# Reordered drain of the attention/GCN pipeline: earlier LSTM gate matmuls, chain 1's first LSTM step pulled into phase 1, last two residual adds moved to VectorE

A Trainium2 kernel in raw Bass, reviewed for correctness before it was run.

## The reference

~~~python
import numpy as np
import jax
import jax.numpy as jnp
def _softmax(x, axis=-1):
    return jax.nn.softmax(x, axis=axis)
def _gelu(x):
    return jax.nn.gelu(x, approximate=True)
def _silu(x):
    return jax.nn.silu(x)
def _sigmoid(x):
    return jax.nn.sigmoid(x)
def _layernorm(x, axis=-1, eps=1e-05):
    m = jnp.mean(x, axis=axis, keepdims=True)
    v = jnp.var(x, axis=axis, keepdims=True)
    return (x - m) / jnp.sqrt(v + eps)
def _scatter_add(tgt, idx, src, axis=0):
    return tgt.at[idx].add(src)
def _segment_sum(src, seg, n):
    return jax.ops.segment_sum(src, seg, n)
kernel_name = 'mk_adj_resnorm_d2_adj_r2_3d3980'
def setup_inputs(seed: int=0):
    np.random.seed(seed)
    _w = jnp.asarray
    def _rec_inputs():
        import jax
        import jax.numpy as jnp
        _gk = jax.random.key(seed)
        x = -0.0005207 + 1.001 * jax.random.normal(jax.random.fold_in(_gk, 1), (64, 128, 128), jnp.float32)
        _a = jax.random.bernoulli(jax.random.fold_in(_gk, 2), 0.015625, (128, 128))
        _a = jnp.logical_or(_a, jnp.eye(128, dtype=bool))
        _af = _a.astype(jnp.float32)
        adj = _af
        return (x, adj)
    x, adj = _rec_inputs()
    def _L0_gnn_setup():
        import jax, jax.numpy as jnp
        import numpy as np
        B, N, IN_DIM, OUT_DIM, H = (2, 2048, 128, 128, 4)
        HEAD_DIM = OUT_DIM // H
        EDGE_P = 0.01
        key = jax.random.key(seed)
        k1, k2, k3 = jax.random.split(key, 3)
        h = jax.random.normal(k1, (B, N, IN_DIM), dtype=jnp.float32)
        W = jax.random.normal(k2, (IN_DIM, 3 * OUT_DIM), dtype=jnp.float32) / np.sqrt(IN_DIM)
        adj = (jax.random.uniform(k3, (N, N)) < EDGE_P).astype(jnp.float32)
        adj = jnp.maximum(adj, jnp.eye(N, dtype=jnp.float32))
        return {'h': h, 'W': W, 'adj': adj}
    _L0_gnn_all = _L0_gnn_setup()
    _L0_gnn_in = {k: v for k, v in _L0_gnn_all.items() if k in ('W',)}
    del _L0_gnn_all
    def _L1_gnn_setup():
        import jax, jax.numpy as jnp
        import numpy as np
        B, T, D, H = (64, 1024, 128, 128)
        MAX_SKIP = 4
        def _lstm_last(Wih, Whh, bih, bhh, xs):
            N, _, Hd = xs.shape
            bias = bih + bhh
            def step(carry, x_t):
                h, c = carry
                g = x_t @ Wih.T + h @ Whh.T + bias
                i, f, gg, o = jnp.split(g, 4, axis=-1)
                c = jax.nn.sigmoid(f) * c + jax.nn.sigmoid(i) * jnp.tanh(gg)
                h = jax.nn.sigmoid(o) * jnp.tanh(c)
                return ((h, c), None)
            init = (jnp.zeros((N, Hd), xs.dtype), jnp.zeros((N, Hd), xs.dtype))
            (h_last, _), _ = jax.lax.scan(step, init, jnp.swapaxes(xs, 0, 1))
            return h_last
        key = jax.random.key(seed)
        ks = jax.random.split(key, 8)
        s = 0.05
        x = jax.random.normal(ks[0], (B, T, D), jnp.float32)
        adj = jax.random.uniform(ks[1], (T, T), jnp.float32) / T
        Wg0 = jax.random.normal(ks[2], (D, H), jnp.float32) * s
        bg0 = jnp.zeros((H,), jnp.float32)
        Wg1 = jax.random.normal(ks[3], (H, H), jnp.float32) * s
        bg1 = jnp.zeros((H,), jnp.float32)
        Wih = jax.random.normal(ks[4], (MAX_SKIP, 4 * H, H), jnp.float32) * s
        Whh = jax.random.normal(ks[5], (MAX_SKIP, 4 * H, H), jnp.float32) * s
        bih = jax.random.normal(ks[6], (MAX_SKIP, 4 * H), jnp.float32) * s
        bhh = jax.random.normal(ks[7], (MAX_SKIP, 4 * H), jnp.float32) * s
        return dict(x=x, adj=adj, Wg0=Wg0, bg0=bg0, Wg1=Wg1, bg1=bg1, Wih=Wih, Whh=Whh, bih=bih, bhh=bhh)
    _L1_gnn_all = _L1_gnn_setup()
    _L1_gnn_in = {k: v for k, v in _L1_gnn_all.items() if k in ('Wg0', 'bg0', 'Wg1', 'bg1', 'Wih', 'Whh', 'bih', 'bhh')}
    del _L1_gnn_all
    return {'x': x, 'adj': adj, 'L0_gnn_W': _L0_gnn_in['W'], 'L1_gnn_Wg0': _L1_gnn_in['Wg0'], 'L1_gnn_bg0': _L1_gnn_in['bg0'], 'L1_gnn_Wg1': _L1_gnn_in['Wg1'], 'L1_gnn_bg1': _L1_gnn_in['bg1'], 'L1_gnn_Wih': _L1_gnn_in['Wih'], 'L1_gnn_Whh': _L1_gnn_in['Whh'], 'L1_gnn_bih': _L1_gnn_in['bih'], 'L1_gnn_bhh': _L1_gnn_in['bhh']}
def reference(x, adj, L0_gnn_W, L1_gnn_Wg0, L1_gnn_bg0, L1_gnn_Wg1, L1_gnn_bg1, L1_gnn_Wih, L1_gnn_Whh, L1_gnn_bih, L1_gnn_bhh):
    import jax
    import jax.numpy as jnp
    def _L0_gnn_ref(h, W, adj):
        import jax, jax.numpy as jnp
        import numpy as np
        B, N, IN_DIM, OUT_DIM, H = (2, 2048, 128, 128, 4)
        HEAD_DIM = OUT_DIM // H
        EDGE_P = 0.01
        Bn, Nn, _ = h.shape
        qkv = h @ W
        qkv = qkv.reshape(Bn, Nn, 3, H, HEAD_DIM).transpose(2, 0, 3, 1, 4)
        q, k, v = (qkv[0], qkv[1], qkv[2])
        mask = jnp.where(adj == 0, -jnp.inf, 0.0)
        scores = jnp.einsum('bhid,bhjd->bhij', q, k) / np.sqrt(HEAD_DIM) + mask
        attn = jax.nn.softmax(scores, axis=-1)
        out = jnp.einsum('bhij,bhjd->bhid', attn, v)
        return out.transpose(0, 2, 1, 3).reshape(Bn, Nn, OUT_DIM)
    def _L1_gnn_ref(x, adj, Wg0, bg0, Wg1, bg1, Wih, Whh, bih, bhh):
        import jax, jax.numpy as jnp
        import numpy as np
        B, T, D, H = (64, 1024, 128, 128)
        MAX_SKIP = 4
        def _lstm_last(Wih, Whh, bih, bhh, xs):
            N, _, Hd = xs.shape
            bias = bih + bhh
            def step(carry, x_t):
                h, c = carry
                g = x_t @ Wih.T + h @ Whh.T + bias
                i, f, gg, o = jnp.split(g, 4, axis=-1)
                c = jax.nn.sigmoid(f) * c + jax.nn.sigmoid(i) * jnp.tanh(gg)
                h = jax.nn.sigmoid(o) * jnp.tanh(c)
                return ((h, c), None)
            init = (jnp.zeros((N, Hd), xs.dtype), jnp.zeros((N, Hd), xs.dtype))
            (h_last, _), _ = jax.lax.scan(step, init, jnp.swapaxes(xs, 0, 1))
            return h_last
        h = jax.nn.relu(jnp.einsum('ts,bsh->bth', adj, x @ Wg0 + bg0))
        h = jax.nn.relu(jnp.einsum('ts,bsh->bth', adj, h @ Wg1 + bg1))
        Bv, Tv, Hd = h.shape
        for p in range(1, MAX_SKIP + 1):
            nw = Tv // p
            wins = h[:, :nw * p, :].reshape(Bv * nw, p, Hd)
            last = _lstm_last(Wih[p - 1], Whh[p - 1], bih[p - 1], bhh[p - 1], wins)
            idx = jnp.arange(nw) * p + (p - 1)
            h = h.at[:, idx, :].set(last.reshape(Bv, nw, Hd))
        return h
    x = _layernorm(x + _L0_gnn_ref(x, L0_gnn_W, adj), axis=-1)
    x = _layernorm(x + _L1_gnn_ref(x, adj, L1_gnn_Wg0, L1_gnn_bg0, L1_gnn_Wg1, L1_gnn_bg1, L1_gnn_Wih, L1_gnn_Whh, L1_gnn_bih, L1_gnn_bhh), axis=-1)
    return x
_drawn_inputs = setup_inputs
def setup_inputs(seed=0):
    import zlib
    import numpy as np
    out = dict(_drawn_inputs(seed))
    spreads = {'L1_gnn_bg0': (0.0, 0.58), 'L1_gnn_bg1': (0.0, 0.573)}
    factors = {'L1_gnn_Whh': 8.0, 'L1_gnn_bih': 2.875, 'L1_gnn_bhh': 2.926}
    for name, (base, spread) in spreads.items():
        noise = np.random.default_rng([zlib.crc32(name.encode()), seed]).standard_normal(out[name].shape)
        drawn = base * np.exp(spread * noise) if base else spread * noise
        out[name] = jnp.asarray(drawn.astype(out[name].dtype))
    for name, factor in factors.items():
        out[name] = (out[name] * factor).astype(out[name].dtype)
    return out
~~~

## The kernel before

This version passed the check below.

Parts that the change does not touch are left out, as marked.

~~~python
from contextlib import ExitStack
import concourse.bass as bass
from concourse import mybir
F32 = mybir.dt.float32
F32R = mybir.dt.float32r
BF16 = mybir.dt.bfloat16
ALU = mybir.AluOpType
ACT = mybir.ActivationFunctionType
AX = mybir.AxisListType
D = 128
HEADS = 4
HD = D // HEADS
GB = 4
GW = GB * D
EPS = 1e-5
MASKED = -1e30
ATTN_LAG = 4
UNROLL = 4
UB = 8
UW = UB * D
MAX_SKIP = 4
GATE_I, GATE_F, GATE_G, GATE_O = range(4)
BANK = ((4, 2, 6, 7), (3, 1, 5, 0))
def need(eng, sem, n):
    if isinstance(n, int) and n <= 0:
        return
# ... lines 27 to 34 left out
def adjacent_residual_kernel(nc, x_cols, x_rows, adj, adj_t, w_qkv, w_g0, b_g0, w_g1, b_g1,
# ... lines 36 to 40 left out
    with ExitStack() as top:
        def sb(name, shape, dt=F32, ctx=top):
            return ctx.enter_context(nc.sbuf_tensor(name, shape, dt))
        def sem(name):
            return top.enter_context(nc.semaphore(name))
        psum = top.enter_context(nc.psum_tensor("psum", [D, 8, GW], F32))
# ... lines 47 to 61 left out
        with ExitStack() as ctx:
# ... lines 63 to 134 left out
            def holds(it, lag):
                return not isinstance(it, int) or 0 <= it - lag < groups
            def last_with_pv(it):
                return isinstance(it, int) and it == groups + 1
            FIRST_SPLIT = 3
# ... lines 140 to 143 left out
            def iterations(eng, body):
# ... lines 145 to 151 left out
                for it in range(begin + turns * UNROLL, groups + ATTN_LAG):
                    body(it, it % UNROLL)
            def slot_dmas(it, j, lag):
                return (it - j) * 8 + 16 * ((j - lag) // 2)
            def cols(g, width=GW):
                return bass.ds(g * width, width)
            def phase1_sync(sp):
                def body(it, j):
# ... lines 160 to 177 left out
                    if holds(it, 2):
                        need(sp, res_ready, passed)
                        sp.dma_start(xr[:, j % 2], x_rows[:, bass.ds(at2, GW)]).then_inc(xr_in[j % 2], 16)
                sp.dma_start(wq[:], w_qkv).then_inc(wq_in, 16)
                iterations(sp, body)
                for s in x1_kept:
                    sp.wait_ge(s, 16 * (groups // 2))
                sp.wait_ge(w1_in, 16)
            N_CONSTS = 9
            def phase1_tensor(pe):
# ... lines 188 to 207 left out
                def scores(it, j, b):
# ... lines 209 to 217 left out
                    nc.tensor.matmul(bank, q_sb[:, (j + 1) % 2, b * D:(b + 1) * D],
                                     k_sb[(j + 1) % 2][:, :, b * D:(b + 1) * D],
                                     start=False, stop=True).then_inc(score_mm, 1)
                def attention_rows(it, j, drained):
                    g = it - 3
                    pe.wait_ge(ot_ready, g + 1)
                    if not drained:
                        pe.wait_ge(q_ready, it + 1)
                    elif last_with_pv(it - 1):
                        pe.wait_ge(att_ready, g)
                    else:
                        pe.wait_ge(y1_ready, g)
                    for b in range(GB):
                        mm = nc.tensor.transpose(psum[:, 0, b * D:(b + 1) * D],
# ... lines 232 to 241 left out
                def first_layer_y(it, j):
                    g = it - 3
                    pe.wait_ge(x1_ready, g + 1)
                    if not norms(it):
                        pe.wait_ge(y1_ready, g)
                    else:
                        pe.wait_ge(att_ready, g + (2 if last_with_pv(it) else 1))
                    for b in range(GB):
                        mm = nc.tensor.matmul(psum[:, 0, b * D:(b + 1) * D], x1[:, (j + 1) % 2, b * D:(b + 1) * D],
                                              adjt_sb[:], start=True, stop=True)
                    mm.then_inc(y1_mm, 1)
                def first_layer_h(it, j, drained):
                    g = it - 3
                    pe.wait_ge(y1_ready, g + 1)
                    if holds(it, 4):
                        pe.wait_ge(y2_ready, it - 3)
# ... lines 258 to 262 left out
                    mm.then_inc(h1_mm, 1)
                def second_layer_y(it, j, drained):
                    g = it - 4
                    pe.wait_ge(h1_ready, g + 1)
# ... lines 267 to 271 left out
                    mm.then_inc(y2_mm, 1)
                def second_layer_h(it, j, drained):
                    g = it - 4
                    pe.wait_ge(y2_ready, g + 1)
# ... lines 276 to 279 left out
                    nc.tensor.matmul(psum[:, 2, :], wg1[:], y2[:, j % 2, :], start=True, stop=True).then_inc(h2_mm, 1)
                def lstm_product(c, k, gate, bank_read, n):
                    pe.wait_ge(bank_read, n)
                    nc.tensor.matmul(psum[:, BANK[c][gate], :], w_in1[:, gate * D:(gate + 1) * D],
                                     h2_cols[:, cols(UB // GB * c + k)], start=True, stop=True).then_inc(gate_mm[c], 1)
                def body(it, j):
# ... lines 286 to 289 left out
                    if holds(it, 0):
                        pe.wait_ge(xt_in[j % 2], slot_dmas(it, j, 0) + 16)
                        need(pe, *((y1_ready, it - 3) if holds(it, 4) else (q_ready, it)))
                        if isinstance(it, int) and it == FIRST_SPLIT:
# ... lines 294 to 318 left out
                    if holds(it, 4) and not drained_late:
                        second_layer_y(it, j, drained)
                    if holds(it, 2):
                        transposes_of_p(it, j, 1)
# ... lines 323 to 325 left out
                    if holds(it, 4) and not drained_late:
                        second_layer_h(it, j, drained)
                    if holds(it, 2):
                        transposes_of_p(it, j, 2)
                        probs_times_v(it, j, 1)
                    if holds(it, 1):
                        scores(it, j, 3)
                    if last_with_pv(it):
                        pe.wait_ge(w1_in, 16)
                        pe.wait_ge(h2_ready, UB // GB + 1)
                        transposes_of_p(it, j, 3)
                        probs_times_v(it, j, 2)
                        probs_times_v(it, j, 3)
                        attention_rows(it + 1, j + 1, drained)
                        lstm_product(0, 0, GATE_I, shifted, groups * GB)
                    if last_with_pv(it):
                        lstm_product(0, 0, GATE_G, pt_ready, groups * GB)
                    if holds(it, 3) and not drained_late:
                        first_layer_y(it, j)
                    if last_with_pv(it):
                        lstm_product(0, 0, GATE_O, ot_ready, groups)
                    if holds(it, 2) and not last_with_pv(it):
                        transposes_of_p(it, j, 3)
                        probs_times_v(it, j, 2)
                    if holds(it, 3) and not drained_late:
                        first_layer_h(it, j, drained)
                    if drained_late:
                        lstm_product(1, 0, GATE_I, shifted, groups * GB)
                        lstm_product(1, 0, GATE_G, pt_ready, groups * GB)
                        first_layer_y(it, j)
                        second_layer_y(it, j, drained)
                        lstm_product(0, 1, GATE_I, gate_ready[0], 1)
                        first_layer_h(it, j, drained)
                        second_layer_h(it, j, drained)
                        lstm_product(0, 1, GATE_G, gate_ready[0], 2)
                        second_layer_y(it + 1, j + 1, drained)
                        lstm_product(1, 0, GATE_O, y1_ready, groups)
                        second_layer_h(it + 1, j + 1, drained)
                        lstm_product(0, 1, GATE_O, gate_ready[0], 3)
                    if holds(it, 2) and not last_with_pv(it):
                        probs_times_v(it, j, 3)
                pe.wait_ge(wq_in, 16)
                iterations(pe, body)
            def phase1_scalar(act):
                def exps(it, j, b):
                    n = (it - 1) * GB + b
                    act.wait_ge(shifted, n + 1)
                    need(act, pt_mm, n - 7)
                    need(act, den_ready, n - 7)
                    nc.scalar.activation(pr[:, (j + 1) % 2, b, :], sc[:, b % 2, :], ACT.Exp).then_inc(exp_ready, 1)
                def copies_of_pt(it, b):
                    n = (it - 2) * GB + b
                    act.wait_ge(pt_mm, n + 1)
                    need(act, pv_mm, n - 1)
                    nc.scalar.activation(pt[:, b % 2, :], psum[:, 5 + b % 2, :], ACT.Copy).then_inc(pt_ready, 1)
                def copy_of_y2(it, j):
                    act.wait_ge(y2_mm, it - 3)
                    nc.scalar.activation(y2[:, j % 2, :], psum[:, 1, :], ACT.Copy).then_inc(y2_ready, 1)
                def relu_of_h2(it, j):
                    act.wait_ge(h2_added, it - 3)
                    nc.scalar.activation(h2_cols[:, cols(it - 4)], h2a[:, j % 2, :], ACT.Relu).then_inc(h2_ready, 1)
                def store_x1(it, j):
                    act.wait_ge(x1_ready, it - 3)
                    act.dma_start(x1_rows[:, cols(it - 4)], x1[:, j % 2]).then_inc(x1_kept[j % 2], 16)
                def relu_of_h1(it, j):
                    act.wait_ge(h1_added, it - 2)
                    need(act, y2_mm, it - 4)
                    nc.scalar.activation(h1[:, (j + 1) % 2, :], h1a[:, (j + 1) % 2, :], ACT.Relu).then_inc(h1_ready, 1)
                def copy_of_ot(it, j):
                    act.wait_ge(pv_mm, (it - 1) * GB)
                    need(act, ot_rows, it - 3)
                    nc.scalar.activation(ot[:, j % 2, :], psum[:, 7, :], ACT.Copy).then_inc(ot_ready, 1)
                def body(it, j):
                    late = isinstance(it, int) and it >= groups + 2
                    if isinstance(it, int) and it == groups + 3:
                        copy_of_y2(it, j)
                        step_gate(act, 1, 0, 0, 2)
                        relu_of_h2(it, j)
                        return
                    if holds(it, 0):
                        need(act, score_mm, (it - 1) * GB)
                        act.wait_ge(q_mm, it + 1)
                        nc.scalar.activation(q_sb[:, j % 2, :], psum[:, 0, :], ACT.Copy,
                                             scale=float(HD) ** -0.5).then_inc(q_ready, 1)
                        act.wait_ge(k_mm, it + 1)
                        for h in range(HEADS):
                            ins = nc.scalar.activation(k_sb[j % 2][HD * h:HD * h + HD, h, :],
                                                       psum[HD * h:HD * h + HD, 1, :], ACT.Copy)
                        ins.then_inc(k_ready, 1)
                    if holds(it, 2):
# ... lines 416 to 422 left out
                    if holds(it, 1):
                        exps(it, j, 1)
                    if last_with_pv(it):
                        copies_of_pt(it, 2)
                        copies_of_pt(it, 3)
                        copy_of_ot(it, j)
                    if holds(it, 3):
                        g3, s3 = it - 3, (j + 1) % 2
                        need(act, y1_mm, g3 - 1)
                        need(act, x1_kept[s3], slot_dmas(it, j, 3))
                        act.wait_ge(shift_ready, g3 + 1)
                        for b in range(GB):
                            ins = nc.scalar.activation(x1[:, s3, b * D:(b + 1) * D], res[:, s3, b * D:(b + 1) * D],
                                                       ACT.Identity, bias=nmr[:, s3, b:b + 1], scale=rstd[:, s3, b:b + 1])
                        ins.then_inc(x1_ready, 1)
                    if holds(it, 2) and not last_with_pv(it):
                        copies_of_pt(it, 2)
                    if holds(it, 1):
                        exps(it, j, 2)
                    if holds(it, 3):
                        act.wait_ge(y1_mm, it - 2)
                        need(act, h1_mm, it - 4)
                        nc.scalar.activation(y1[:, (j + 1) % 2, :], psum[:, 0, :], ACT.Copy).then_inc(y1_ready, 1)
                    if holds(it, 4) and not norms(it):
                        copy_of_y2(it, j)
                    if holds(it, 2) and not last_with_pv(it):
                        copies_of_pt(it, 3)
                    if late:
                        step_gate(act, 0, 0, 0, 2)
                        relu_of_h1(it, j)
                        step_tanh(act, 0, 0, 0)
                        store_x1(it, j)
                        store_x1(it + 1, j + 1)
                    if holds(it, 4):
                        relu_of_h2(it, j)
                        if not late:
                            store_x1(it, j)
                    if late:
                        step_gate(act, 1, 0, 0, 0)
                        step_gate(act, 1, 0, 0, 1)
                    if last_with_pv(it):
                        act.wait_ge(score_mm, groups * GB)
                        step_gate(act, 0, 0, 0, 0)
                    if holds(it, 1):
                        exps(it, j, 3)
                    if holds(it, 2) and not last_with_pv(it):
                        copy_of_ot(it, j)
                    if holds(it, 3) and not late:
                        relu_of_h1(it, j)
                    if last_with_pv(it):
                        step_gate(act, 0, 0, 0, 1)
                act.wait_ge(k_zeroed, 2)
                iterations(act, body)
            def phase1_vector(dve):
# ... lines 477 to 482 left out
                ins.then_inc(mask_ready, 1)
                nc.vector.tensor_reduce(deg_col[:], adj_sb[:], AX.X, ALU.add).then_inc(setup_dve, 1)
                nc.vector.tensor_tensor(b_lstm[:], b_raw[:, 0], b_raw[:, 1], ALU.add)
                dve.wait_ge(setup_dve, 2)
                nc.vector.tensor_scalar(bias0[:], bg0[:], deg_col[:, 0:1], None, ALU.mult).then_inc(setup_dve, 1)
# ... lines 488 to 500 left out
                def shift(it, j, b):
                    n = (it - 1) * GB + b
                    dve.wait_ge(max_ready, n + 1)
                    need(dve, exp_ready, n - 1)
                    nc.vector.tensor_tensor(sc[:, b % 2, :].rearrange("p (h k) -> p h k", h=HEADS),
                                            psum[:, 3 + b % 2, :].rearrange("p (h k) -> p h k", h=HEADS),
                                            mx[:, b % 2, :].unsqueeze(2).to_broadcast([D, HEADS, D]),
                                            ALU.subtract).then_inc(shifted, 1)
                def sums(it, j, b):
                    n = (it - 1) * GB + b
                    dve.wait_ge(exp_ready, n + 1)
                    nc.vector.tensor_reduce(den[:, (j + 3) % 4, b * HEADS:(b + 1) * HEADS],
                                            pr[:, (j + 1) % 2, b, :].rearrange("p (h k) -> p h k", h=HEADS),
                                            AX.X, ALU.add).then_inc(den_ready, 1)
                def add_h2_bias(it, j):
                    dve.wait_ge(h2_mm, it - 3)
                    need(dve, h2_ready, it - 4)
                    nc.vector.tensor_tensor(h2a[:, j % 2, :].rearrange("p (b t) -> p b t", b=GB),
                                            psum[:, 2, :].rearrange("p (b t) -> p b t", b=GB),
                                            bias1[:].unsqueeze(1).to_broadcast([D, GB, D]),
                                            ALU.add).then_inc(h2_added, 1)
                def scaled_attention(it, j):
                    g3 = it - 3
                    dve.wait_ge(den_ready, (g3 + 1) * GB)
                    nc.vector.reciprocal(rden[:], den[:, (j + 1) % 4, :]).then_inc(rden_ready, 1)
                    dve.wait_ge(rden_ready, g3 + 1)
                    dve.wait_ge(ot_rows, g3 + 1)
                    need(dve, res_ready, g3 - 1)
                    nc.vector.tensor_tensor(att[:, (j + 1) % 2, :].rearrange("p (a d) -> p a d", d=HD),
                                            psum[:, 0, :].rearrange("p (a d) -> p a d", d=HD),
                                            rden[:].unsqueeze(2).to_broadcast([D, GB * HEADS, HD]),
                                            ALU.mult).then_inc(att_ready, 1)
                def statistics(it, j):
                    dve.wait_ge(res_ready, it - 2)
                    for b in range(GB):
                        ins = nc.vector.bn_stats(st6[:, b, :], res[:, (j + 1) % 2, b * D:(b + 1) * D])
                    ins.then_inc(stats_ready, 1)
                def moments(it, j):
                    dve.wait_ge(stats_ready, it - 2)
                    nc.vector.tensor_copy(tick[:, 1:2], tick[:, 0:1])
                    for b in range(GB):
                        ins = nc.vector.bn_aggr(mv[:, (j + 1) % 2, b, :], st6[:, b, :])
                    ins.then_inc(moments_ready, 1)
                def body(it, j):
                    g3 = it - 3
                    if isinstance(it, int) and it == groups + 2:
                        step_cell(dve, 0, 0, 0)
                    if holds(it, 0):
                        dve.wait_ge(v_mm, it + 1)
                        need(dve, pv_mm, (it - 3) * GB)
                        nc.vector.tensor_copy(v_sb[:, j % 4, :], psum[:, 2, :]).then_inc(v_ready, 1)
                    if norms(it):
                        scaled_attention(it, j)
                    if holds(it, 1):
                        max_of(it, j, 0)
                        shift(it, j, 0)
                    if norms(it):
                        statistics(it, j)
                        moments(it, j)
                    if holds(it, 1):
                        max_of(it, j, 1)
                        shift(it, j, 1)
                        sums(it, j, 0)
                        max_of(it, j, 2)
                        sums(it, j, 1)
                        shift(it, j, 2)
                    if holds(it, 4) and norms(it):
                        add_h2_bias(it, j)
                    if last_with_pv(it):
                        scaled_attention(it + 1, j + 1)
                        statistics(it + 1, j + 1)
                        moments(it + 1, j + 1)
                    if holds(it, 1):
                        max_of(it, j, 3)
                        sums(it, j, 2)
                        shift(it, j, 3)
                    if holds(it, 3):
                        dve.wait_ge(h1_mm, g3 + 1)
                        need(dve, h1_ready, g3 - 1)
                        nc.vector.tensor_tensor(h1a[:, (j + 1) % 2, :].rearrange("p (b t) -> p b t", b=GB),
                                                psum[:, 1, :].rearrange("p (b t) -> p b t", b=GB),
                                                bias0[:].unsqueeze(1).to_broadcast([D, GB, D]),
                                                ALU.add).then_inc(h1_added, 1)
                    if holds(it, 4) and not norms(it):
                        add_h2_bias(it, j)
                    if isinstance(it, int) and it == groups + 2:
                        step_h(dve, 0, 0, 0)
                    if holds(it, 1):
                        sums(it, j, 3)
                iterations(dve, body)
            def phase1_gpsimd(pool):
                for k_slot in k_sb:
                    nc.gpsimd.memset(k_slot[:], 0.0).then_inc(k_zeroed, 1)
                nc.gpsimd.memset(minus_half[:], -0.5).then_inc(half_set, 1)
                nc.gpsimd.memset(eps[:], EPS).then_inc(half_set, 1)
                nc.gpsimd.memset(zero[:], 0.0).then_inc(half_set, 1)
                pool.wait_ge(half_set, 3)
                for n in range(6):
                    p, part = n // 2, n % 2
                    pool.wait_ge(w_in[n % 2], 16 * (n // 2 + 1))
                    nc.gpsimd.tensor_copy(w_hi[:, p, part, :], w_raw[:, n % 2, :]).then_inc(w_hi_done, 1)
                    pool.wait_ge(w_hi_done, n + 1)
                    nc.gpsimd.tensor_tensor(w_lo[:, p, part, :], w_raw[:, n % 2, :],
                                            w_hi[:, p, part, :].bitcast(F32), ALU.subtract).then_inc(w_split, 1)
                def norm(it, j):
                    g3 = it - 3
                    s3 = (j + 1) % 2
                    pool.wait_ge(att_ready, g3 + 1)
                    pool.wait_ge(xr_in[s3], slot_dmas(it, j, 3) + 16)
                    need(pool, x1_ready, g3 - 1)
                    nc.gpsimd.tensor_tensor(res[:, s3, :], att[:, s3, :], xr[:, s3, :], ALU.add).then_inc(res_ready, 1)
                    pool.wait_ge(moments_ready, g3 + 1)
                    nc.gpsimd.tensor_tensor(veps[:, s3, :], mv[:, s3, :, 1], eps[:, 0:GB], ALU.add).then_inc(veps_ready, 1)
                    nc.gpsimd.tensor_tensor(neg_mean[:], zero[:, 0:GB], mv[:, s3, :, 0], ALU.subtract).then_inc(neg_ready, 1)
                    pool.wait_ge(veps_ready, g3 + 1)
                    need(pool, x1_ready, g3 - 1)
                    nc.gpsimd.tensor_tensor(rstd[:, s3, :], veps[:, s3, :], minus_half[:, 0:GB], ALU.pow).then_inc(rstd_ready, 1)
                    pool.wait_ge(neg_ready, g3 + 1)
                    pool.wait_ge(rstd_ready, g3 + 1)
                    nc.gpsimd.tensor_tensor(nmr[:, s3, :], neg_mean[:], rstd[:, s3, :], ALU.mult).then_inc(shift_ready, 1)
                def split_x(it, j):
                    g = it + 1
                    pool.wait_ge(xt_in[(j + 1) % 2], slot_dmas(it, j, -1) + 16)
                    pool.wait_ge(k_mm, g)
                    nc.gpsimd.tensor_tensor(x_parts[:, 0, :].rearrange("p (b t) -> p b t", b=GB),
                                            xt[:, (j + 1) % 2, :].rearrange("p (b t) -> p b t", b=GB),
                                            ones[:].unsqueeze(1).to_broadcast([D, GB, D]), ALU.mult).then_inc(x_hi_done, 1)
                    pool.wait_ge(x_hi_done, g - (FIRST_SPLIT - 1))
                    nc.gpsimd.tensor_tensor(x_parts[:, 1, :], xt[:, (j + 1) % 2, :], x_parts[:, 0, :].bitcast(F32),
                                            ALU.subtract).then_inc(x_split, 1)
                def body(it, j):
# ... lines 632 to 635 left out
                    if last_with_pv(it):
                        norm(it + 1, j + 1)
                pool.wait_ge(ones_ready, 1)
                iterations(pool, body)
        with ExitStack() as ctx:
# ... lines 641 to 687 left out
            def h_view(ap, slot):
# ... lines 689 to 691 left out
                return ap[:, :, s:D // p * p - p + s + 1:p]
            def step_gate(act, c, i, k, m):
                p, s, _ = slots[k]
                gate = slot_gates(s)[m]
# ... lines 696 to 701 left out
                nc.scalar.activation(gates[c][:, gate, 0:n], psum[:, BANK[c][gate], 0:n],
                                     ACT.Tanh if gate == GATE_G else ACT.Sigmoid,
                                     bias=b_lstm[:, p - 1, gate:gate + 1]).then_inc(gate_ready[c], 1)
            def step_tanh(act, c, i, k):
                n = width(slots[k])
                act.wait_ge(cell_ready[c], i * n_slots + (k + 1))
                nc.scalar.activation(tanh_c[c][:, 0:n], cell[c][:, 0:n], ACT.Tanh).then_inc(tanh_ready[c], 1)
            def step_cell(dve, c, i, k):
                n = width(slots[k])
                g_in = gates[c][:, :, 0:n]
# ... lines 712 to 715 left out
                else:
# ... lines 717 to 722 left out
                    nc.vector.tensor_tensor(cell[c][:, 0:n], ig[c][:, 0:n], fc[c][:, 0:n],
                                            ALU.add).then_inc(cell_ready[c], 1)
            def step_h(dve, c, i, k):
                slot = slots[k]
                dve.wait_ge(tanh_ready[c], i * n_slots + (k + 1))
# ... lines 728 to 745 left out
            EARLY = 4
# ... lines 747 to 753 left out
            def phase2_tensor(pe):
                def products(c, i, k, with_previous, part):
                    slot = slots[k]
                    p, s, half = slot
# ... lines 758 to 825 left out
                def rows(c, i, half, bank):
# ... lines 827 to 834 left out
                    mm.then_inc(rows_mm[c], 1)
                def body(i, with_previous):
                    for k in range(n_slots):
                        for c in range(2):
                            if slots[k][1] > 0 and not (c == 0 and slots[k][1] == 1 and k > EARLY):
                                products(c, i, k, with_previous, "inputs")
                            if with_previous or (k > 0 and (k, c) != (1, 0)):
                                products(c, i, k, with_previous, "rest")
                            if c == 0 and k >= EARLY and slots[k][1] == 0:
                                products(0, i, k + 1, with_previous, "inputs")
                            if with_previous and k < 2:
                                rows(c, i, k, GATE_F)
                def tail(i):
                    for c in range(2):
                        rows(c, i, 0, GATE_F)
                        rows(c, i, 1, GATE_I)
                pairs(pe, body, tail)
            def phase2_scalar(act):
                def normalized(c, batches):
                    for b in batches:
                        at = slice(b % GB * D, (b % GB + 1) * D)
                        ins = nc.scalar.activation(out_sb[c][:, b // GB, at], res2[c][:, b // GB, at], ACT.Identity,
                                                   bias=unit_nmr[c][:, b:b + 1], scale=unit_rstd[c][:, b:b + 1])
                    return ins
                def body(i, with_previous):
                    for k, slot in enumerate(slots):
                        if k == 2 and not with_previous:
                            phase1_over(act)
                        for c in range(2):
                            if not with_previous and (k, c) == (0, 0):
                                continue
                            for m in range(len(slot_gates(slot[1]))):
                                if k > 0 or with_previous:
                                    step_gate(act, c, i, k, m)
                            step_tanh(act, c, i, k)
                def tail(i):
                    for c in range(2):
                        act.wait_ge(out_sent[c], 16 * (n_pairs - 1))
                        for half in range(2):
                            act.wait_ge(shift2_ready[c], i + half)
                            last = (c, half) == (1, 1)
                            normalized(c, range(half * GB, half * GB + (2 if last else GB))).then_inc(out_ready[c], 1)
                pairs(act, body, tail)
            def phase2_vector(dve):
                def residual(c, i, half, bank):
                    dve.wait_ge(rows_mm[c], i * 2 - 1 + half)
                    nc.vector.tensor_tensor(res2[c][:, half, :], psum[:, BANK[c][bank], :],
                                            x1_rows[:, pair_cols(i - 1, c, half)], ALU.add).then_inc(res2_ready[c], 1)
                def statistics(c, i, half):
                    dve.wait_ge(res2_ready[c], i * 2 - 1 + half)
                    for b in range(half * GB, (half + 1) * GB):
                        ins = nc.vector.bn_stats(unit_stats[c][:, b, :], res2[c][:, half, b % GB * D:(b % GB + 1) * D])
                    ins.then_inc(stats2_ready[c], 1)
                def moments(c, n_stats, batches):
                    dve.wait_ge(stats2_ready[c], n_stats)
                    nc.vector.tensor_copy(tick[:, 1:2], tick[:, 0:1])
                    for b in batches:
                        ins = nc.vector.bn_aggr(unit_moments[c][:, b, :], unit_stats[c][:, b, :])
                    ins.then_inc(moments2_ready[c], 1)
                def body(i, with_previous):
                    for k in range(n_slots):
                        if k == 2 and not with_previous:
                            phase1_over(dve)
                        for c in range(2):
                            if not with_previous and (k, c) == (0, 0):
                                continue
                            step_cell(dve, c, i, k)
                            if with_previous:
                                if k < 2:
                                    residual(c, i, k, GATE_F)
                                elif k < 4:
                                    statistics(c, i, k - 2)
                                elif k == 4:
                                    moments(c, i * 2, range(UB))
                            step_h(dve, c, i, k)
                    if with_previous:
                        for c in range(2):
                            dve.wait_ge(out_ready[c], i)
                def tail(i):
                    halves = [(c, half) for c in range(2) for half in range(2)]
                    for n in range(len(halves) + 2):
                        if n < len(halves):
                            c, half = halves[n]
                            residual(c, i, half, (GATE_F, GATE_I)[half])
                        if n > 1:
                            c, half = halves[n - 2]
# ... lines 921 to 930 left out
                pairs(dve, body, tail)
            def phase2_gpsimd(pool):
                def scales(c, at, n):
                    pool.wait_ge(moments2_ready[c], n)
                    nc.gpsimd.tensor_tensor(unit_veps[c][:, at], unit_moments[c][:, at, 1], eps[:, at], ALU.add).then_inc(veps2_ready[c], 1)
                    nc.gpsimd.tensor_tensor(unit_neg_mean[c][:, at], zero[:, at], unit_moments[c][:, at, 0],
                                            ALU.subtract).then_inc(neg2_ready[c], 1)
                    pool.wait_ge(veps2_ready[c], n)
                    nc.gpsimd.tensor_tensor(unit_rstd[c][:, at], unit_veps[c][:, at], minus_half[:, at], ALU.pow).then_inc(rstd2_ready[c], 1)
                    pool.wait_ge(neg2_ready[c], n)
                    pool.wait_ge(rstd2_ready[c], n)
                    nc.gpsimd.tensor_tensor(unit_nmr[c][:, at], unit_neg_mean[c][:, at], unit_rstd[c][:, at],
                                            ALU.mult).then_inc(shift2_ready[c], 1)
                def first_lo(c, i):
                    hi, lo = (h_view(h_split[c][:, x], slots[0]) for x in range(2))
                    pool.wait_ge(hi_ready[c], i * splits + 1)
                    nc.gpsimd.tensor_tensor(lo, h_view(h_all[c], slots[0]), hi.bitcast(F32),
                                            ALU.subtract).then_inc(split_ready[c], 1)
                for c in range(2):
                    first_lo(c, 0)
                with pool.Fori(1, n_pairs) as i:
# ... lines 952 to 955 left out
                    for c in range(2):
                        scale, add = (v[c][:].unsqueeze(2).to_broadcast([D, UB, D]) for v in (unit_rstd, unit_nmr))
                        unit = out_sb[c][:].rearrange("p a (b d) -> p (a b) d", d=D)
                        nc.gpsimd.tensor_tensor(unit, res2[c][:].rearrange("p a (b d) -> p (a b) d", d=D), scale,
                                                ALU.mult).then_inc(scaled2_ready[c], 1)
                        pool.wait_ge(shift2_ready[c], i)
                        pool.wait_ge(scaled2_ready[c], i)
                        nc.gpsimd.tensor_tensor(unit, unit, add, ALU.add).then_inc(out_ready[c], 1)
                    for c in range(2):
                        pool.wait_ge(out_sent[c], i * 16)
                for c in range(2):
                    for half in range(2):
# ... lines 968 to 983 left out
        def phase1_over(eng):
            eng.wait_ge(h2_ready, groups)
            for kept in x1_kept:
                eng.wait_ge(kept, 16 * (groups // 2))
        with nc.Block() as block:
            @block.sync
# ... lines 990 to 1004 left out
            @block.gpsimd
            def _(pool):
                phase1_gpsimd(pool)
                phase2_gpsimd(pool)
def kernel(x, adj, L0_gnn_W, L1_gnn_Wg0, L1_gnn_bg0, L1_gnn_Wg1, L1_gnn_bg1,
# ... lines 1010 to 1033 left out
    args = [nc.dram_tensor(name, a.shape, mybir.dt.from_np(a.dtype), kind="ExternalInput").ap()
            for name, a in arrays.items()]
    out = nc.dram_tensor("out", (nodes, batches * feats), F32, kind="ExternalOutput").ap()
# ... lines 1037 to 1041 left out
~~~

## The change

The change shortens the hand-over from the pipelined attention and graph layers to the LSTM phase. TensorE issues some gate products earlier, and chain 1's first cell, tanh and hidden state are computed inside the last phase 1 iteration instead of at the start of phase 2. VectorE takes over the residual add for the last two groups, which removes a GpSimd round trip before the layer-norm statistics. The wait in `add_h2_bias` is relaxed to match the two slots of `h2a`.

~~~diff
--- before.py
+++ after.py
@@ -335,11 +335,10 @@
                         pe.wait_ge(h2_ready, UB // GB + 1)
                         transposes_of_p(it, j, 3)
                         probs_times_v(it, j, 2)
                         probs_times_v(it, j, 3)
+                        lstm_product(0, 0, GATE_I, shifted, groups * GB)
                         attention_rows(it + 1, j + 1, drained)
-                        lstm_product(0, 0, GATE_I, shifted, groups * GB)
-                    if last_with_pv(it):
                         lstm_product(0, 0, GATE_G, pt_ready, groups * GB)
                     if holds(it, 3) and not drained_late:
                         first_layer_y(it, j)
                     if last_with_pv(it):
@@ -355,12 +354,12 @@
                         first_layer_y(it, j)
                         second_layer_y(it, j, drained)
                         lstm_product(0, 1, GATE_I, gate_ready[0], 1)
                         first_layer_h(it, j, drained)
+                        lstm_product(1, 0, GATE_O, y1_ready, groups)
                         second_layer_h(it, j, drained)
+                        second_layer_y(it + 1, j + 1, drained)
                         lstm_product(0, 1, GATE_G, gate_ready[0], 2)
-                        second_layer_y(it + 1, j + 1, drained)
-                        lstm_product(1, 0, GATE_O, y1_ready, groups)
                         second_layer_h(it + 1, j + 1, drained)
                         lstm_product(0, 1, GATE_O, gate_ready[0], 3)
                     if holds(it, 2) and not last_with_pv(it):
                         probs_times_v(it, j, 3)
@@ -398,9 +397,12 @@
                 def body(it, j):
                     late = isinstance(it, int) and it >= groups + 2
                     if isinstance(it, int) and it == groups + 3:
                         copy_of_y2(it, j)
+                        step_gate(act, 1, 0, 0, 1)
                         step_gate(act, 1, 0, 0, 2)
+                        relu_of_h2(it - 1, j - 1)
+                        step_tanh(act, 1, 0, 0)
                         relu_of_h2(it, j)
                         return
                     if holds(it, 0):
                         need(act, score_mm, (it - 1) * GB)
@@ -452,15 +454,13 @@
                         relu_of_h1(it, j)
                         step_tanh(act, 0, 0, 0)
                         store_x1(it, j)
                         store_x1(it + 1, j + 1)
-                    if holds(it, 4):
+                    if holds(it, 4) and not late:
                         relu_of_h2(it, j)
-                        if not late:
-                            store_x1(it, j)
+                        store_x1(it, j)
                     if late:
                         step_gate(act, 1, 0, 0, 0)
-                        step_gate(act, 1, 0, 0, 1)
                     if last_with_pv(it):
                         act.wait_ge(score_mm, groups * GB)
                         step_gate(act, 0, 0, 0, 0)
                     if holds(it, 1):
@@ -513,9 +513,9 @@
                                             pr[:, (j + 1) % 2, b, :].rearrange("p (h k) -> p h k", h=HEADS),
                                             AX.X, ALU.add).then_inc(den_ready, 1)
                 def add_h2_bias(it, j):
                     dve.wait_ge(h2_mm, it - 3)
-                    need(dve, h2_ready, it - 4)
+                    need(dve, h2_ready, it - 5)
                     nc.vector.tensor_tensor(h2a[:, j % 2, :].rearrange("p (b t) -> p b t", b=GB),
                                             psum[:, 2, :].rearrange("p (b t) -> p b t", b=GB),
                                             bias1[:].unsqueeze(1).to_broadcast([D, GB, D]),
                                             ALU.add).then_inc(h2_added, 1)
@@ -529,8 +529,14 @@
                     nc.vector.tensor_tensor(att[:, (j + 1) % 2, :].rearrange("p (a d) -> p a d", d=HD),
                                             psum[:, 0, :].rearrange("p (a d) -> p a d", d=HD),
                                             rden[:].unsqueeze(2).to_broadcast([D, GB * HEADS, HD]),
                                             ALU.mult).then_inc(att_ready, 1)
+                def residual(it, j):
+                    s3 = (j + 1) % 2
+                    dve.wait_ge(att_ready, it - 2)
+                    dve.wait_ge(xr_in[s3], slot_dmas(it, j, 3) + 16)
+                    dve.wait_ge(x1_ready, it - 4)
+                    nc.vector.tensor_tensor(res[:, s3, :], att[:, s3, :], xr[:, s3, :], ALU.add).then_inc(res_ready, 1)
                 def statistics(it, j):
                     dve.wait_ge(res_ready, it - 2)
                     for b in range(GB):
                         ins = nc.vector.bn_stats(st6[:, b, :], res[:, (j + 1) % 2, b * D:(b + 1) * D])
@@ -541,8 +547,13 @@
                     for b in range(GB):
                         ins = nc.vector.bn_aggr(mv[:, (j + 1) % 2, b, :], st6[:, b, :])
                     ins.then_inc(moments_ready, 1)
                 def body(it, j):
+                    if isinstance(it, int) and it == groups + 3:
+                        step_cell(dve, 1, 0, 0)
+                        add_h2_bias(it, j)
+                        step_h(dve, 1, 0, 0)
+                        return
                     g3 = it - 3
                     if isinstance(it, int) and it == groups + 2:
                         step_cell(dve, 0, 0, 0)
                     if holds(it, 0):
@@ -550,8 +561,10 @@
                         need(dve, pv_mm, (it - 3) * GB)
                         nc.vector.tensor_copy(v_sb[:, j % 4, :], psum[:, 2, :]).then_inc(v_ready, 1)
                     if norms(it):
                         scaled_attention(it, j)
+                        if last_with_pv(it):
+                            residual(it, j)
                     if holds(it, 1):
                         max_of(it, j, 0)
                         shift(it, j, 0)
                     if norms(it):
@@ -567,8 +580,9 @@
                     if holds(it, 4) and norms(it):
                         add_h2_bias(it, j)
                     if last_with_pv(it):
                         scaled_attention(it + 1, j + 1)
+                        residual(it + 1, j + 1)
                         statistics(it + 1, j + 1)
                         moments(it + 1, j + 1)
                     if holds(it, 1):
                         max_of(it, j, 3)
@@ -604,12 +618,13 @@
                                             w_hi[:, p, part, :].bitcast(F32), ALU.subtract).then_inc(w_split, 1)
                 def norm(it, j):
                     g3 = it - 3
                     s3 = (j + 1) % 2
-                    pool.wait_ge(att_ready, g3 + 1)
-                    pool.wait_ge(xr_in[s3], slot_dmas(it, j, 3) + 16)
-                    need(pool, x1_ready, g3 - 1)
-                    nc.gpsimd.tensor_tensor(res[:, s3, :], att[:, s3, :], xr[:, s3, :], ALU.add).then_inc(res_ready, 1)
+                    if not isinstance(it, int) or it <= groups:
+                        pool.wait_ge(att_ready, g3 + 1)
+                        pool.wait_ge(xr_in[s3], slot_dmas(it, j, 3) + 16)
+                        need(pool, x1_ready, g3 - 1)
+                        nc.gpsimd.tensor_tensor(res[:, s3, :], att[:, s3, :], xr[:, s3, :], ALU.add).then_inc(res_ready, 1)
                     pool.wait_ge(moments_ready, g3 + 1)
                     nc.gpsimd.tensor_tensor(veps[:, s3, :], mv[:, s3, :, 1], eps[:, 0:GB], ALU.add).then_inc(veps_ready, 1)
                     nc.gpsimd.tensor_tensor(neg_mean[:], zero[:, 0:GB], mv[:, s3, :, 0], ALU.subtract).then_inc(neg_ready, 1)
                     pool.wait_ge(veps_ready, g3 + 1)
@@ -860,13 +875,12 @@
                     for k, slot in enumerate(slots):
                         if k == 2 and not with_previous:
                             phase1_over(act)
                         for c in range(2):
-                            if not with_previous and (k, c) == (0, 0):
+                            if not with_previous and k == 0:
                                 continue
                             for m in range(len(slot_gates(slot[1]))):
-                                if k > 0 or with_previous:
-                                    step_gate(act, c, i, k, m)
+                                step_gate(act, c, i, k, m)
                             step_tanh(act, c, i, k)
                 def tail(i):
                     for c in range(2):
                         act.wait_ge(out_sent[c], 16 * (n_pairs - 1))
@@ -895,9 +909,9 @@
                     for k in range(n_slots):
                         if k == 2 and not with_previous:
                             phase1_over(dve)
                         for c in range(2):
-                            if not with_previous and (k, c) == (0, 0):
+                            if not with_previous and k == 0:
                                 continue
                             step_cell(dve, c, i, k)
                             if with_previous:
                                 if k < 2:
~~~

## The check

The check is the build for the chip, then a run in the instruction-level simulator with its race detector on. The run must end, and the outputs must be finite and agree with the reference within bounds. The ways it can end:

A. it passes
B. a data race: two accesses to the same memory (SBUF, PSUM or DRAM) that nothing orders, a PSUM bank conflict among them
C. a semaphore race: a wait that different increments can meet, or an increment or clear that is not ordered with a wait and can change what the wait sees
D. deadlock or hang: instructions wait on each other for ever, whether the build finds the cycle, the simulator stops, or the run times out
E. NaN or inf turns up in an output or on the way
F. wrong values: finite, but they differ from the reference by more than the check allows
G. a read of memory that was never written or still holds another tile's data, or an access out of bounds
H. the build refuses the kernel: no space, an operand or instruction that the hardware rules do not allow, or a check of the builder such as low-precision accumulation
I. the chip stops the program with an error

## The review, before the run

With 64 batches and `GB = 4`, `groups` is 16. The tail is `it` = 16 to 19, with `last_with_pv` at 17 and `late` at 18.

**`res_ready` now has two producers.** GpSimd adds for `it` 3..16, which gives 14 increments. VectorE adds for 17 and 18, which gives 16 in total. VectorE's `statistics(16)` waits for `res_ready >= 14`, so every GpSimd increment precedes VectorE's first. Reuse of `att` by `scaled_attention(18)` needs 14, and the last `xr` reload should need no more. The guard `it <= groups` and the calls `residual(17)` and `residual(18)` cover each group once.

**Buffers around the moved add.**
- `xr_in` for (17,1) gives 128 - 16 + 16 = 128 on slot 0, which is eight loads. (18,2) gives 128 on slot 1.
- Overwriting a `res` slot needs the x1 activation of two groups earlier. `dve.wait_ge(x1_ready, it - 4)` gives 13 and 14, which is exact.
- `mv` was protected by GpSimd's later `res` increment, and that ordering is gone. `x1_ready >= 14` implies `shift_ready >= 14`, so `norm(16)` has finished reading the slot that `moments(18)` overwrites. The same holds for 17 against 15.
- `st6` is reused after `moments(17)`. The `rden_ready` wait in `scaled_attention(18)` is on a later VectorE instruction.
- The same-engine reads of `att` and `res` have semaphore waits, as the Trainium skill's VectorE page requires.

**`h2a`.** Group g = `it - 4` overwrites group g-2, so `h2_ready >= g - 1 = it - 5` is the right double-buffer bound. At 19 it needs 14, which `relu_of_h2(17)` supplies. The relu for 18 is moved, not dropped: `relu_of_h2(it - 1, j - 1)` reads slot 0 and writes `cols(14)`.

**PSUM banks.**
- Chain 0 I (bank 4) waits for `shifted >= 64`, so moving it before `attention_rows` is safe.
- Chain 1 O (bank 0) waits for `y1_ready >= 16`, the last reader of y1.
- Bank 1 runs y2(14), h1(15), y2(15), with `y2_ready >= 15` and `h1_ready >= 16` between them.
- Bank 2 order is unchanged. The hidden wait in `second_layer_h` can be met whether it names `h2_added` or `h2_ready`.
- Gate order per chain stays I, G, O, so the `gate_mm` counts still match.

**Deadlock.** At 18, TensorE issues h1(15), chain 1 O, h2(14), y2(15). ScalarE supplies `h1_ready` 16 before its chain 1 gates. At 19 ScalarE copies y2, does gates G and O, relu(18), then tanh. VectorE does the cell, `add_h2_bias(19)`, then `step_h`. The cell needs only gates; the add needs h2(15), which needs `y2_ready` 16. No cycle appears. Phase 2 skips k = 0 for both chains on ScalarE and VectorE, so that step is neither repeated nor lost.

**Least trusted: the relaxed wait in the runtime loop.** `need` visibly skips only Python integers at or below zero. If the loop begins at `it = 4`, which the lag of 4 and the unroll of 4 suggest, `it - 5` is a register value of -1 on its first trip. The old bound was 0 there. A signed compare passes at once; an unsigned one would hang, and a builder check could refuse it. The loop start and the rest of `need` are not shown.

**Second doubt: SBUF shared between the two inner contexts.** Phase 2 buffers can reuse phase 1 space. Chain 1's `cell` write now precedes `add_h2_bias(19)`, and its tanh and hidden-state writes need no longer follow `relu_of_h2(19)`. An alias with `y2`, `wg1` or `h2a` would now race. Chain 0's buffers were already written while these were live, so a symmetric layout is probably clean.

Numerics are unchanged: the same fp32 add on another engine.

A 0.62, B 0.13, C 0.03, D 0.12, E 0.01, F 0.03, G 0.02, H 0.03, I 0.01

Forecast: A

## The result

The version failed with a data race.

~~~text
RaceCondition: Single-core race (core 0)
WRITE(neg_mean) without proper synchronization with prior op READ(neg_mean) which is Pool instruction #122, but this WRITE is only synchronized with Pool instructions through #121.
Prior Instruction I-5818 :  PL TensorTensor wait:S[rstd_ready]>=15 out=[dt.float32@nmr_set:[[8, 128], [1, 4]]] in=[dt.float32@neg_mean_set:[[4, 128], [1, 4]], dt.float32@rstd_set:[[8, 128], [1, 4]]] op=AluOpType.mult  update:S[shift_ready]++1
Current Instruction I-5821 :  PL TensorTensor out=[dt.float32@neg_mean_set:[[4, 128], [1, 4]]] in=[dt.float32@zero_set:[[8, 128], [1, 4]], dt.float32@mv_set+8:[[16, 128], [2, 4]]] op=AluOpType.subtract  update:S[neg_ready]++1
~~~

## The repair

A later version passed the same check. Against the failing version:

~~~diff
--- before.py
+++ after.py
@@ -620,18 +620,20 @@
                     g3 = it - 3
                     s3 = (j + 1) % 2
                     if not isinstance(it, int) or it <= groups:
                         pool.wait_ge(att_ready, g3 + 1)
                         pool.wait_ge(xr_in[s3], slot_dmas(it, j, 3) + 16)
                         need(pool, x1_ready, g3 - 1)
                         nc.gpsimd.tensor_tensor(res[:, s3, :], att[:, s3, :], xr[:, s3, :], ALU.add).then_inc(res_ready, 1)
                     pool.wait_ge(moments_ready, g3 + 1)
                     nc.gpsimd.tensor_tensor(veps[:, s3, :], mv[:, s3, :, 1], eps[:, 0:GB], ALU.add).then_inc(veps_ready, 1)
+                    if isinstance(it, int) and it > groups:
+                        pool.wait_ge(shift_ready, g3)
                     nc.gpsimd.tensor_tensor(neg_mean[:], zero[:, 0:GB], mv[:, s3, :, 0], ALU.subtract).then_inc(neg_ready, 1)
                     pool.wait_ge(veps_ready, g3 + 1)
                     need(pool, x1_ready, g3 - 1)
                     nc.gpsimd.tensor_tensor(rstd[:, s3, :], veps[:, s3, :], minus_half[:, 0:GB], ALU.pow).then_inc(rstd_ready, 1)
                     pool.wait_ge(neg_ready, g3 + 1)
                     pool.wait_ge(rstd_ready, g3 + 1)
                     nc.gpsimd.tensor_tensor(nmr[:, s3, :], neg_mean[:], rstd[:, s3, :], ALU.mult).then_inc(shift_ready, 1)
                 def split_x(it, j):
                     g = it + 1
~~~

## Why

The fault is an ordering that the change took away without replacing. `neg_mean` has one slot. `norm` writes it with `zero - mean` and reads it in the closing multiply into `nmr`, which increments `shift_ready`. `veps`, `rstd` and `nmr` are indexed by `s3`; `neg_mean[:]` is not.

No wait in `norm` names the previous group's multiply. Before the change, an indirect path covered it. GpSimd issued group g3's residual add after group g3-1's multiply, and the add incremented `res_ready`. VectorE's `statistics` waited for that, `moments` followed, and GpSimd then waited on `moments_ready`. That wait carried knowledge of the add, and so of all earlier GpSimd work, the multiply included.

The change puts the add under `if not isinstance(it, int) or it <= groups:` and gives the last two groups to VectorE's `residual`. For those groups `moments_ready` no longer comes back from a GpSimd instruction of the same trip.

The message gives the trips. The prior read waits for `rstd_ready >= 15`, so g3 + 1 = 15: group 14, `norm(17)`, writing slot 0 of `nmr`. The current write reads `mv_set+8`, slot 1, and so belongs to the call after it, `norm(18)`, group 15.

What reaches GpSimd through `moments_ready >= 16`? `residual(18)` waits for `x1_ready >= 14`. That implies `shift_ready >= 14`, which is group 13's multiply, one short. `attention_rows(18)` waits for `ot_ready >= 16` and, in the `last_with_pv(it - 1)` branch, for `att_ready >= 15`. ScalarE's copy behind `ot_ready` comes before its x1 activation of group 14, so neither wait covers group 14's multiply. GpSimd's own `rstd_ready >= 15` wait covers the power just before the multiply. This fits "only synchronized with Pool instructions through #121", with the multiply as #122.

`norm(17)` was not named, though its add moved too. The visible code offers a path: in the drained branch, `attention_rows(17)` waits for `y1_ready >= 14`. That needs `x1_ready >= 14` and so group 13's multiply, and `ot_rows` carries this to `scaled_attention(17)` and on to `moments(17)`. The call site of `attention_rows(17)` is left out, so this is a likely reading.

The repair adds `pool.wait_ge(shift_ready, g3)` before the `neg_mean` write when `it > groups`. At g3 = 15 it needs 15, which is the increment of group 14's multiply. That multiply precedes the wait in GpSimd order and does not depend on it, so no cycle arises. The wait names the reader itself, so it is a real cure, not a disguise. At g3 = 14 it needs 14, and the message does not show whether this trip requires it. Earlier trips keep the path through the GpSimd add and need no extra wait.

The hunk adds only this wait. The moved gate products, chain 1's earlier step and the `it - 5` bound in `add_h2_bias` stand in the version that passed, so they did not cause the failure.

## On a chip

Harm on a chip looks unlikely but is not excluded. The Trainium skill's GPSIMD reference says each core starts the next Pool instruction once it finishes its share of the last, and reports stale reads where a different core wrote the data; here the read and the later write cover the same 128 partitions, so each core meets both in its own order. No measurement of this same-core write after read is shown.

## The review in hindsight

The review named the mechanism and applied it too narrowly: "`mv` was protected by GpSimd's later `res` increment, and that ordering is gone." It then closed `mv` with `x1_ready >= 14` and went on to `st6`. It did not carry the question on to GpSimd's own scratch, which was left off the buffer list.

The lines were visible. `neg_mean[:]` carries no slot index, unlike `veps[:, s3, :]` and `rstd[:, s3, :]`, so its overwrite must follow the previous group's multiply, not the one two groups back. The bound the review computed, `shift_ready >= 14`, is enough for the two-slot `mv` and one short for `neg_mean`, which needs 15.

Data race was its second most likely letter, but on the ground of shared SBUF between the phases. That worry and the main one, the `it - 5` wait, both concern code that the passing version keeps.

## What to carry to other kernels

When an instruction moves to another engine, list every ordering its semaphore increment carried for the engine it leaves, including that engine's reuse of its own scratch. For each buffer, take the slot count first: one slot needs the previous trip's last reader finished, two slots need the reader two trips back. A round trip through another engine can be the only thing ordering two instructions of one engine, so look for an explicit wait on the reader's own semaphore once that round trip is gone.
